# A change to a kernel

A Trainium2 kernel in raw Bass. Each change is traced through the code before it is run; then its result is given, and at the end why.

## The inputs

From the reference program:

~~~python
kernel_name = 'mk_adaln_ffn_d1_seqx_r4_7a4c13'
~~~

The reference program's inputs, by name, type and shape:

~~~text
x: float32 [32, 256, 256]
fside_BxSxS_0: float32 [32, 256, 256]
itok_B_0_5: int32 [32]
L0_cond_braak_embed: float32 [6, 256]
L0_ffn_norm_w: float32 [256]
L0_ffn_w1: float32 [1024, 256]
L0_ffn_w3: float32 [1024, 256]
L0_ffn_w2: float32 [256, 1024]
L0_ffn_gate_w: float32 [8, 256]
L0_ffn_a1: float32 [8, 16, 256]
L0_ffn_b1: float32 [8, 1024, 16]
L0_ffn_a3: float32 [8, 16, 256]
L0_ffn_b3: float32 [8, 1024, 16]
L0_ffn_a2: float32 [8, 16, 1024]
L0_ffn_b2: float32 [8, 256, 16]
~~~

## The kernel

This version passes the check below. Parts that the changes do not touch are left out, as marked.

~~~python
from contextlib import ExitStack
import concourse.bass as bass
from concourse import mybir
from concourse.alu_op_type import AluOpType as ALU
F32 = mybir.dt.float32
F32R = mybir.dt.float32r
BF16 = mybir.dt.bfloat16
I32 = mybir.dt.int32
ACT = mybir.ActivationFunctionType
AXIS = mybir.AxisListType
P = 128
BATCH, S, D = 32, 256, 256
F, E, R = 1024, 8, 16
STAGES = 6
ER = E * R
SC = S // P
DC = D // P
FC = F // P
TILE = 512
KT = TILE // P
TILES = BATCH * S // TILE
# ... lines 22 to 24 left out
RING = 4
# ... lines 26 to 28 left out
def adaln_moe_ffn(nc, x, side, itok, embed, norm_w, w1, w3, w2, gate_w, a1, b1, a3, b3, a2, b2, out):
    ctx = ExitStack()
    with ctx:
        def sem(name):
            return ctx.enter_context(nc.semaphore(name))
        def sems(name, n):
            return [sem(f"{name}{k}") for k in range(n)]
# ... lines 36 to 42 left out
        ident = sb(ctx, "ident", [P, P])
# ... lines 44 to 47 left out
        w2T = split("w2T", [P, FC, D])
# ... lines 49 to 55 left out
        gateT = sb(ctx, "gateT", [P, DC, E])
# ... lines 57 to 75 left out
        gate_in = sb(ctx, "gate_in", [E, D])
        nw = sb(ctx, "nw", [P, DC])
        bias = sb(ctx, "bias", [P, SC, BATCH])
# ... lines 79 to 82 left out
        GATE = slice(P, P + E)
        early = ExitStack()
        w1_in = sb(early, "w1_in", [P, FC, D])
        w3_in = sb(early, "w3_in", [P, FC, D])
        w2_in = sb(early, "w2_in", [P, DC, F])
        b1_in = sb(early, "b1_in", [P, E, FC * R])
        b3_in = sb(early, "b3_in", [P, E, FC * R])
        b1_by_j = sb(early, "b1_by_j", [P, FC, E, R])
        b3_by_j = sb(early, "b3_by_j", [P, FC, E, R])
        a1_in = sb(early, "a1_in", [ER, D])
        a3_in = sb(early, "a3_in", [ER, D])
        a2_in = sb(early, "a2_in", [ER, F])
        b2_in = sb(early, "b2_in", [P, DC, E, R])
        x_in = [sb(early, f"x_in{k}", [P, SC, D]) for k in range(RING)]
        kv = [sb(early, f"kv{k}", [P, SC, D]) for k in range(RING)]
        q = [sb(early, f"q{k}", [P, SC, D]) for k in range(2)]
        qT = [split(f"qT{k}", [P, DC * S], early) for k in range(2)]
        kT = [split(f"kT{k}", [P, DC * S], early) for k in range(2)]
        prob = [sb(early, f"prob{k}", [P, SC, S]) for k in range(2)]
        value = [split(f"value{k}", [P, SC, D], early) for k in range(2)]
        probT = [split(f"probT{k}", [P, SC * S], early) for k in range(2)]
        oT = [sb(early, f"oT{k}", [P, DC, SC, O_STRIDE]) for k in range(2)]
        gram_diag = sb(early, "gram_diag", [P, SC, P])
        embed_in = sb(early, "embed_in", [STAGES, S])
        itok_in = sb(early, "itok_in", [STAGES, BATCH], I32)
        itok_f = sb(early, "itok_f", [STAGES, BATCH])
        stage_hot = sb(early, "stage_hot", [STAGES, BATCH])
        early.close()
        late = ctx
        t_in = [sb(late, f"t_in{k}", [P, 2, DC, S]) for k in range(2)]
        t_scaled = sb(late, "t_scaled", [P, DC, TILE])
        t_hi = [sb(late, f"t_hi{k}", [P, DC, TILE], F32R) for k in range(2)]
        t_lo = [sb(late, f"t_lo{k}", [P, DC, TILE], F32R) for k in range(2)]
# ... lines 116 to 137 left out
        x_out = [sb(late, f"x_out{k}", [P, KT, D]) for k in range(2)]
        const_ready = sem("const_ready")
        stage_loaded = sem("stage_loaded")
# ... lines 141 to 146 stand in the diff
        b2_loaded = sem("b2_loaded")
        b_loaded = sem("b_loaded")
        stage_ready = sem("stage_ready")
        gate_wT_ready = sem("gate_wT_ready")
        gate_w_copied = sem("gate_w_copied")
        b_ordered = sem("b_ordered")
        wT_ready = sem("wT_ready")
        w_hi_ready = sem("w_hi_ready")
# ... lines 155 to 162 stand in the diff
        qkT_lo_ready = sem("qkT_lo_ready")
        scores_ready = sem("scores_ready")
        max_ready = sem("max_ready")
        prob_ready = sem("prob_ready")
        value_hi_ready = sem("value_hi_ready")
        value_lo_ready = sem("value_lo_ready")
# ... lines 169 to 177 left out
        t_stored = sems("t_stored", 2)
# ... lines 179 to 184 left out
        tile_loaded = sems("tile_loaded", 2)
        x_loaded = sems("x_loaded", 2)
        out_stored = sems("out_stored", 2)
# ... lines 188 to 192 left out
        v_ready = sem("v_ready")
        v_hi_ready = sem("v_hi_ready")
        v_lo_ready = sem("v_lo_ready")
# ... lines 196 to 222 left out
        def f32(ap):
            return ap.bitcast(F32)
        jobs = []
# ... lines 226 to 228 left out
        jobs.append(([(128 * (2 * c + w), 128, a13_in[w][:, c * P:(c + 1) * P], ER)
                      for c in range(DC) for w in range(2)],
                     [(256 * c, 256, a13T[0][:, c].rearrange("p w e -> p (w e)"),
                       a13T[1][:, c].rearrange("p w e -> p (w e)"), nw_at(c)) for c in range(DC)]))
        for src, dst in ((w1_in, w1T), (w3_in, w3T)):
            for c in range(DC):
                for j0 in range(0, FC, 4):
# ... lines 236 to 253 stand in the diff
                         [(0, 512, a2T[0][:, j0:j0 + 4].rearrange("p j e -> p (j e)"),
                           a2T[1][:, j0:j0 + 4].rearrange("p j e -> p (j e)"), 1.0)]))
        B2_JOB = len(jobs)
        jobs.append(([(128 * c, 128, b2_in[:, c].rearrange("p e r -> p (e r)"), P) for c in range(DC)],
# ... lines 258 to 280 stand in the diff
        y_bank, sa_bank, ba_bank = (bank[4], bank[5]), bank[6], bank[7]
        @block.sync
        def _(sp):
            x_rows = x.rearrange("b (h p) d -> (b h) p d", p=P)
# ... lines 285 to 298 stand in the diff
                             "p (d h) s -> p d h s", d=DC), oT[c % 2][:, :, :, 0:P]
                             ).then_inc(t_stored[c % 2], 16)
            def store_rows(r):
                sp.wait_ge(rows_copied, r + 1)
                cols = bass.ds(GCOLS * r, GCOLS)
                sp.dma_start(hot_scratch[:, :, cols].rearrange("w e c n -> (w e) c n"), hot_rows[:, :]
# ... lines 305 to 326 stand in the diff
                             ).then_inc(b2_loaded, 16)
            for c in range(1, ROWS_STEP):
                step(c)
            def load_t(c):
                par = c % 2
                sp.dma_start(t_in[par][:, :, :, :].rearrange("p b c s -> p b (c s)"),
                             t_seqs[bass.ds(2 * c, 2)].rearrange("b p n -> p b n")
                             ).then_inc(tile_loaded[par], 16)
            def load_masks(c):
                par, cols = c % 2, bass.ds(KT * c, KT)
                for w, dst in enumerate((mask1, mask_d)):
                    rows = hot_scratch[w, :, cols].rearrange("e k n -> e (k n)").unsqueeze(1)
                    sp.dma_start(dst[par][:, :], rows.to_broadcast([E, R, TILE])).then_inc(tile_loaded[par], 16)
            def load_scales(c):
                par, cols = c % 2, bass.ds(KT * c, KT)
                for w, dst in enumerate((rho, rstd)):
                    row = scale_scratch[w, cols].rearrange("k n -> (k n)")
                    sp.dma_start(dst[par][:, :], row.partition_broadcast(P)).then_inc(tile_loaded[par], 16)
            def load_tile(c):
                sp.wait_ge(z_lo_ready, c - 1)
                load_t(c)
                sp.wait_ge(rows_stored, 32 * (c // 2 + 1))
                load_masks(c)
                load_scales(c)
            def load_tile_part(k):
                c = k // 3
                if k == 0:
                    sp.wait_ge(wT_ready, JOBS)
                    for p in range(2):
                        sp.wait_ge(t_stored[p], 32)
                    load_t(c)
                    store_rows(0)
                if k == 1:
                    sp.wait_ge(rows_stored, 32)
# ... lines 361 to 369 left out
            def load_x(c):
                sp.dma_start(x_out[c % 2][:, :, :],
                             x_rows[bass.ds(KT * c, KT)].rearrange("k p d -> p k d")
                             ).then_inc(x_loaded[c % 2], 16)
            def store_out(c):
                half = KT // 2
                for ready, k in ((out_a_ready, 0), (out_b_ready, half)):
                    sp.wait_ge(ready, c + 1)
                    sp.dma_start(out_rows[bass.ds(KT * c + k, half)].rearrange("k p d -> p k d"),
                                 x_out[c % 2][:, k:k + half, :]).then_inc(out_stored[c % 2], 16)
            def last_store_out(c):
                for k in range(KT):
                    sp.wait_ge(out_block_ready, k + 1)
# ... lines 383 to 395 stand in the diff
            load_x(0)
            load_x(1)
            def tile(c, routes=False):
# ... lines 399 to 405 left out
            for c in range(1, TILES - 1):
                tile(c, routes=c in ROUTE_TILES)
            store_out(TILES - 2)
            last_store_out(TILES - 1)
            stored(TILES - 2)
            sp.wait_ge(out_stored[(TILES - 1) % 2], 32 * (TILES // 2 - 1) + 16 * KT)
        @block.gpsimd
        def _(pool):
            nc.gpsimd.memset(ident[:, :], 0.0).then_inc(const_ready, 1)
            pool.wait_ge(const_ready, 1)
            nc.gpsimd.affine_select(out=ident[:, :], in_=ident[:, :], compare_op=ALU.not_equal, fill=1.0,
                                    base=0, pattern=[[-1, P]], channel_multiplier=1).then_inc(const_ready, 1)
            nc.gpsimd.iota(rank_key[:, :], pattern=[[-1, E]], base=E, channel_multiplier=0,
# ... lines 419 to 421 left out
            def value_low(c):
                pool.wait_ge(value_hi_ready, c + 1)
                hi, lo = value[c % 2]
                nc.gpsimd.tensor_tensor(lo[:, :, :], kv[c % RING][:, :, :], f32(hi[:, :, :]), ALU.subtract
                                        ).then_inc(value_lo_ready, 1)
# ... lines 427 to 433 stand in the diff
                last.then_inc(q_ready, 1)
            def place_gate(k):
                pool.wait_ge(gate_w_copied, 1)
                for dc in range(DC):
                    last = nc.gpsimd.tensor_copy(oT[k][:, dc, :, GATE],
# ... lines 439 to 449 stand in the diff
                nc.gpsimd.tensor_tensor(t_lo[c % 2][:, :, :], t_scaled[:, :, :], f32(t_hi[c % 2][:, :, :]),
                                        ALU.subtract).then_inc(t_lo_ready, 1)
            for c in range(BATCH):
# ... lines 453 to 455 left out
                if c in B_STEPS:
                    src, dst = ((b1_in, b1_by_j), (b3_in, b3_by_j))[c - B_STEPS[0]]
                    pool.wait_ge(b_loaded, 16 * B_LOADS)
                    nc.gpsimd.tensor_copy(dst[:, :, :, :].rearrange("p j e r -> p e j r"),
# ... lines 460 to 466 stand in the diff
                half = x_out[c % 2][:, KT // 2:KT, :]
# ... lines 468 to 486 stand in the diff
        def _(act):
            def weight_high(n):
                act.wait_ge(wT_ready, n + 1)
                for col, cols, hi, lo, scale in jobs[n][1]:
                    last = nc.scalar.activation(hi, w_bank[n % 2][:, col:col + cols], ACT.Copy, scale=scale)
                last.then_inc(w_hi_ready, 1)
            def qk_high(c):
# ... lines 494 to 501 stand in the diff
                act.wait_ge(max_ready, c + 1)
                for h in range(SC):
                    last = nc.scalar.activation(prob[c % 2][:, h, :], score_bank[:, h * S:(h + 1) * S], ACT.Exp,
                                                bias=neg_max[c % 2][:, h:h + 1],
                                                accum_out=row_sum[:, SC * c + h:SC * c + h + 1])
                last.then_inc(prob_ready, 1)
            def probT_high(c):
                act.wait_ge(probT_ready, c + 1)
                nc.scalar.activation(probT[c % 2][0][:, :], probT_bank[:, :], ACT.Copy).then_inc(probT_hi_ready, 1)
            def copy_oT(c):
# ... lines 512 to 514 left out
                nc.scalar.activation(oT[c % 2][:, :, :, 0:P].rearrange("p d h s -> p (d h) s"),
                                     o_bank[:, :].rearrange("p (n s) -> p n s", s=P), ACT.Copy).then_inc(oT_copied, 1)
# ... lines 517 to 519 left out
            def copy_rows(r, src, first=False):
# ... lines 521 to 523 left out
                nc.scalar.activation(hot_rows[:, :], src[:, 0:P], ACT.Copy)
                nc.scalar.activation(scale_rows[:, :], src[0:2 * GCOLS, P:2 * P], ACT.Copy).then_inc(rows_copied, 1)
            def step(c, jobs_here=False):
                if c + 1 < BATCH:
                    qk_high(c + 1)
                if jobs_here and c > 0:
                    weight_high(jobs_of(c)[0])
# ... lines 531 to 534 left out
                if jobs_here and c == 0:
                    weight_high(jobs_of(c)[0])
                    weight_high(jobs_of(c)[1])
                probT_high(c)
                if jobs_here and c > 0:
# ... lines 540 to 551 stand in the diff
                    exp_gap(0)
            def t_high(c):
# ... lines 554 to 560 stand in the diff
                nc.scalar.activation(silu_a[j % 2][:, :], h1_bank[j % 2][:, :], ACT.Silu).then_inc(silu_a_ready, 1)
            def second_silu(c, j):
                act.wait_ge(h1_second, chunk_no(c, j) + 1)
                nc.scalar.activation(silu_b[:, :], h1_bank[j % 2][:, :], ACT.Silu).then_inc(silu_b_ready, 1)
            def down_high(c, j, buffer_used=True):
# ... lines 566 to 569 left out
                nc.scalar.activation(br_hi[j % 2][:, :], act_br[j % 2][:, :], ACT.Copy).then_inc(br_hi_ready, 1)
                act.wait_ge(act_s_ready, n + 1)
                nc.scalar.activation(s_hi[j % 2][:, :], act_s[j % 2][:, :], ACT.Copy).then_inc(s_hi_ready, 1)
            def z_high(c):
                act.wait_ge(z_ready, c + 1)
                nc.scalar.activation(z_hi[:, :], z_a[:, :], ACT.Copy).then_inc(z_hi_ready, 1)
            def last_z_high(c):
                for h in range(2):
                    act.wait_ge(z_ready, c + h + 1)
                    cols = slice(h * TILE // 2, (h + 1) * TILE // 2)
                    nc.scalar.activation(z_hi[:, cols], z_a[:, cols], ACT.Copy).then_inc(z_hi_ready, 1)
            def scale_y(c):
                act.wait_ge(y_ready, 2 * c + 2)
                act.wait_ge(rt_ready, c + 1)
                for k in range(KT // 2, KT):
                    last = nc.scalar.activation(y_scaled[:, k - KT // 2, :], y_bank[1][:, (k % 2) * D:(k % 2 + 1) * D],
# ... lines 586 to 600 stand in the diff
                for j in range(1, FC):
                    first_silu(c, j)
                    if j == 2 and not first:
# ... lines 604 to 617 left out
            copy_rows(0, row_bank, first=True)
            for c in range(ROWS_STEP, BATCH):
# ... lines 620 to 622 left out
            end = TILES - 1
            for c in range(TILES):
# ... lines 625 to 628 left out
        def _(dve):
# ... lines 630 to 636 left out
            nc.vector.tensor_copy(bias[:, :, :].rearrange("p h b -> p (h b)"), bias_bank[:, 0:SC * BATCH]
                                  ).then_inc(bias_copied, 1)
            dve.wait_ge(bias_copied, 1)
            def weight_low(n):
                dve.wait_ge(w_hi_ready, n + 1)
                for col, cols, hi, lo, scale in jobs[n][1]:
                    last = nc.vector.scalar_tensor_tensor(lo, w_bank[n % 2][:, col:col + cols], scale, f32(hi),
# ... lines 644 to 658 stand in the diff
                nc.vector.tensor_reduce(neg_max[c % 2][:, :], score_bank[:, :].rearrange("p (h t) -> p h t", h=SC),
                                        AXIS.X, ALU.max, negate=True).then_inc(max_ready, 1)
            def probT_low(c):
                dve.wait_ge(probT_hi_ready, c + 1)
                nc.vector.tensor_tensor(probT[c % 2][1][:, :], probT_bank[:, :], f32(probT[c % 2][0][:, :]),
                                        ALU.subtract).then_inc(probT_lo_ready, 1)
            def keep_gate(c):
                dve.wait_ge(gate_ready, c + 1)
                cols = bass.ds(SC * c, SC)
                halves = gate_bank[:, 0:SC * GATE_STRIDE].rearrange("p (h n) -> p h n", h=SC)
                for h in range(SC):
                    nc.vector.scalar_tensor_tensor(gram_diag[:, h, :], halves[:, h, 0:P], 1.0 / D, ident[:, :],
                                                   ALU.mult, ALU.mult, accum_out=mean_sq[:, SC * c + h:SC * c + h + 1])
# ... lines 672 to 677 left out
            def bcast(ap):
                return ap.unsqueeze(2).to_broadcast([P, GCOLS, E])
            rank = rank_key[:, :].unsqueeze(1).to_broadcast([P, GCOLS, E])
# ... lines 681 to 687 left out
            def route_copy(r):
                cols = bass.ds(GCOLS * r, GCOLS)
# ... lines 690 to 694 left out
                link(r, 2, nc.vector.tensor_tensor(g_z[:, :], mean_sq[:, cols], g_eps[:, :], ALU.add))
# ... lines 696 to 698 left out
            def route_rest(r):
                link(r, 8, nc.vector.scalar_tensor_tensor(g_logits[:, :, :], g_hot1[:, :, :], -3.0e38,
                                                          g_logits[:, :, :], ALU.mult, ALU.add))
# ... lines 702 to 704 left out
            def route_hots(r, first=False):
# ... lines 706 to 708 left out
                link(r, 15, nc.vector.tensor_tensor(hots[:, 1].rearrange("p e c -> p c e"), g_hot2[:, :, :], g_hot1[:, :, :], ALU.subtract))
# ... lines 710 to 731 left out
            def route_gap(r):
                link(r, 27, nc.vector.tensor_tensor(g_t[:, :], g_top2[:, :], g_top1[:, :], ALU.subtract))
                nc.vector.tensor_tensor(g_t[:, :], g_t[:, :], scales[:, 1], ALU.mult).then_inc(gap_ready, 1)
            def route_weight(r):
                dve.wait_ge(rho_ready, r + 1)
                link(r, 28, nc.vector.tensor_scalar(g_y[:, :], scales[:, 0], 1.0, None, ALU.add))
                link(r, 29, nc.vector.reciprocal(g_y[:, :], g_y[:, :]))
                link(r, 30, nc.vector.tensor_scalar(w_first[:, bass.ds(GCOLS * r, GCOLS)], g_y[:, :], 1.0, None, ALU.mult))
            def scale_t(c, dc):
# ... lines 741 to 743 left out
                if dc == DC - 1:
# ... lines 745 to 749 left out
            def load_weight(c, buffer_used=True):
# ... lines 751 to 753 left out
                nc.vector.tensor_scalar(rt[c % 2][:, :], w_first[:, bass.ds(KT * c, KT)], 1.0, None,
# ... lines 755 to 782 left out
            def step(c, jobs_here=False):
                row_max(c)
                if c + 1 < BATCH:
                    qk_low(c + 1)
                if jobs_here and c > 0:
# ... lines 788 to 793 stand in the diff
                probT_low(c)
                if jobs_here and c > 0:
                    weight_low(jobs_of(c)[1])
# ... lines 797 to 810 stand in the diff
            def first_act(c, j):
                dve.wait_ge(h3_first, chunk_no(c, j) + 1)
# ... lines 813 to 815 left out
            def second_act(c, j):
# ... lines 817 to 826 left out
                nc.vector.tensor_tensor(act_s[j % 2][:, :], act_a[j % 2][:, :], act_br[j % 2][:, :], ALU.add
                                        ).then_inc(act_s_ready, 1)
            def down_low(c, j):
                n = chunk_no(c, j)
                dve.wait_ge(br_hi_ready, n + 1)
                nc.vector.tensor_tensor(br_lo[j % 2][:, :], act_br[j % 2][:, :], f32(br_hi[j % 2][:, :]), ALU.subtract)
                dve.wait_ge(s_hi_ready, n + 1)
                nc.vector.tensor_tensor(s_lo[j % 2][:, :], act_s[j % 2][:, :], f32(s_hi[j % 2][:, :]), ALU.subtract
                                        ).then_inc(down_in_ready, 1)
            def last_mask_z(c):
# ... lines 837 to 840 left out
                for h, cols in enumerate(halves):
# ... lines 842 to 845 left out
                    nc.vector.tensor_tensor(z_a[:, cols], z_a[:, cols], z_b[:, cols], ALU.add).then_inc(z_ready, 1)
                for h, cols in enumerate(halves):
                    dve.wait_ge(z_hi_ready, c + h + 1)
                    nc.vector.tensor_tensor(z_lo[:, cols], z_a[:, cols], f32(z_hi[:, cols]), ALU.subtract
                                            ).then_inc(z_lo_ready, 1)
            def mask_z(c):
# ... lines 852 to 857 left out
                nc.vector.tensor_tensor(z_a[:, :], z_a[:, :], z_b[:, :], ALU.add).then_inc(z_ready, 1)
                dve.wait_ge(z_hi_ready, n)
                nc.vector.tensor_tensor(z_lo[:, :], z_a[:, :], f32(z_hi[:, :]), ALU.subtract).then_inc(z_lo_ready, 1)
            def add_residual(c, half, ready):
                dve.wait_ge(y_ready, 2 * c + half + 1)
                dve.wait_ge(x_loaded[c % 2], 16 * (c // 2 + 1))
                for h in range(KT // 2):
                    k = half * KT // 2 + h
                    last = nc.vector.scalar_tensor_tensor(x_out[c % 2][:, k, :], y_bank[half][:, h * D:(h + 1) * D],
                                                          rt[c % 2][:, k:k + 1], x_out[c % 2][:, k, :],
                                                          ALU.mult, ALU.add)
                last.then_inc(ready, 1)
            def last_add_residual(c):
                dve.wait_ge(x_loaded[c % 2], 16 * (c // 2 + 1))
                for k in range(KT):
                    dve.wait_ge(y_ready, 2 * c + k // 2 + 1)
                    nc.vector.scalar_tensor_tensor(x_out[c % 2][:, k, :], y_bank[k // 2][:, k % 2 * D:(k % 2 + 1) * D],
                                                   rt[c % 2][:, k:k + 1], x_out[c % 2][:, k, :],
                                                   ALU.mult, ALU.add).then_inc(out_block_ready, 1)
            def dve_tile(c, first=False, last=False, routes=False):
                mask_u(c, first)
                if first:
                    keep_gate(BATCH - 2)
# ... lines 881 to 884 left out
                for j in range(1, FC):
# ... lines 886 to 889 left out
                    if j == 1 and first:
                        keep_gate(BATCH - 1)
# ... lines 892 to 908 left out
                    if j == 4 and first:
                        for k in range(2):
                            dve.wait_ge(t_stored[k], 16 * BATCH // 2)
            for c in range(BATCH):
                step(c, c in JOB_STEPS)
            end = TILES - 1
            for c in range(TILES):
# ... lines 916 to 921 left out
        def _(pe):
# ... lines 923 to 926 left out
                return nc.tensor.matmul(dst, w_lo, x_hi, start=False, stop=stop, skip_group_check=not grouped)
            def at(parts, *index):
                return parts[0][index], parts[1][index]
# ... lines 930 to 938 stand in the diff
            for h in range(SC):
                last = nc.tensor.matmul(bias_bank[:, h * BATCH:(h + 1) * BATCH], embed_in[:, h * P:(h + 1) * P],
                                        stage_hot[:, :], start=True, stop=True)
            last.then_inc(bias_ready, 1)
# ... lines 943 to 952 stand in the diff
                    pe.wait_ge(b_ordered, 2)
                if n == W2_JOB:
                    pe.wait_ge(w2_loaded, 16)
                if n == A2_JOB:
                    pe.wait_ge(a2_loaded, 16)
                if n == B2_JOB:
                    pe.wait_ge(b2_loaded, 16 * B2_LOADS)
                if n >= 2:
                    pe.wait_ge(w_lo_ready, n - 1)
                for col, cols, src, rows in jobs[n][0]:
                    last = nc.tensor.transpose(w_bank[n % 2][0:P, col:col + cols], src, ident[0:rows, 0:rows])
                last.then_inc(wT_ready, 1)
            def transpose_seq(src, dst):
                for dc in range(DC):
                    for h in range(SC):
                        last = nc.tensor.transpose(dst[:, dc * S + h * P:dc * S + (h + 1) * P],
                                                   src[:, h, dc * P:(dc + 1) * P], ident[:, :])
                return last
# ... lines 971 to 980 stand in the diff
                pe.wait_ge(qkT_lo_ready, c + 1)
                for h in range(SC):
                    for dc in range(DC):
                        last = product(score_bank[:, h * S:(h + 1) * S],
                                       at(qT[c % 2], ALL, slice(dc * S + h * P, dc * S + (h + 1) * P)),
                                       at(kT[c % 2], ALL, slice(dc * S, (dc + 1) * S)), dc == 0, dc == DC - 1)
                last.then_inc(scores_ready, 1)
            def transpose_prob(c):
                pe.wait_ge(prob_ready, c + 1)
                for tc in range(SC):
                    for h in range(SC):
                        last = nc.tensor.transpose(probT_bank[:, tc * S + h * P:tc * S + (h + 1) * P],
                                                   prob[c % 2][:, h, tc * P:(tc + 1) * P], ident[:, :])
                last.then_inc(probT_ready, 1)
            def attend(c):
                pe.wait_ge(value_lo_ready, c + 1)
                pe.wait_ge(probT_lo_ready, c + 1)
                for dc in range(DC):
                    for tc in range(SC):
                        last = product(o_bank[:, dc * S:(dc + 1) * S],
                                       at(value[c % 2], ALL, tc, slice(dc * P, (dc + 1) * P)),
                                       at(probT[c % 2], ALL, slice(tc * S, (tc + 1) * S)), tc == 0, tc == SC - 1)
                last.then_inc(o_ready, 1)
            def gate(c, first=False):
# ... lines 1005 to 1009 left out
                for h in range(SC):
                    for dc in range(DC):
                        last = nc.tensor.matmul(gate_bank[:, h * GATE_STRIDE:(h + 1) * GATE_STRIDE],
                                                oT[c % 2][:, dc, h, 0:P], oT[c % 2][:, dc, h, 0:GATE.stop],
                                                start=(dc == 0), stop=(dc == DC - 1))
                last.then_inc(gate_ready, 1)
            def transpose_rows(r, dst):
                pe.wait_ge(rho_ready, r + 1)
                nc.tensor.transpose(dst[:, 0:P], hots[:, :, :, :].rearrange("p w e c -> p (w e c)"), ident[:, :])
                nc.tensor.transpose(dst[0:2 * GCOLS, P:2 * P], scales[:, :, :].rearrange("p w c -> p (w c)"),
                                    ident[:, :]).then_inc(rows_ready, 1)
            def step(c, jobs_here=False):
                scores(c)
                if c + 1 < BATCH:
                    transpose_qk(c + 1)
                if jobs_here:
                    weight_job(jobs_of(c)[0])
                if jobs_here and c == 0:
# ... lines 1028 to 1033 stand in the diff
                if jobs_here and c > 0:
                    weight_job(jobs_of(c)[1])
# ... lines 1036 to 1045 stand in the diff
            transpose_rows(0, row_bank)
            for c in range(ROWS_STEP, BATCH):
                step(c)
            def low_rank(c):
                pe.wait_ge(t_lo_ready, c + 1)
                for w, dst in ((0, h1_bank[0]), (1, h3_bank[0])):
                    for dc in range(DC):
                        last = product(dst[:, :], at(a13T, ALL, dc, w), (t_hi[c % 2][:, dc], t_lo[c % 2][:, dc]),
                                       dc == 0, dc == DC - 1)
                last.then_inc(u_ready, 1)
            def first_expert(c, j):
# ... lines 1057 to 1066 stand in the diff
                    pe.wait_ge(v_lo_ready, 4 * c + 4)
                pe.wait_ge(act_a_ready, chunk_no(c, j) + 1)
                f = slice(j * P, (j + 1) * P)
# ... lines 1070 to 1074 left out
            def down_y(c, j):
                pe.wait_ge(down_in_ready, chunk_no(c, j) + 1)
                for k in range(KT):
                    last = product(y_block(k), at((s_hi[j % 2], s_lo[j % 2]), ALL, slice(k * P, (k + 1) * P)),
                                   at(w2T, ALL, j), j == 0 and k % 2 == 0, False, grouped=False)
# ... lines 1080 to 1099 left out
            def pe_tile(c, first=False, last=False, routes=False, routed=False):
# ... lines 1101 to 1106 left out
                if first:
                    gate(BATCH - 2)
                    attend(BATCH - 1)
                else:
# ... lines 1111 to 1117 stand in the diff
                        pe.wait_ge(act_b_ready, n + j - 1)
                    first_expert(c, j)
                    if j == 2 and not first:
                        finish_y(c - 1)
                    second_expert(c, j - 1)
                    if j == 1 and first:
                        gate(BATCH - 1)
# ... lines 1125 to 1129 left out
                    if j == 2:
                        if first:
                            pe.wait_ge(gate_read, BATCH)
# ... lines 1133 to 1146 left out
            end = TILES - 1
            for c in range(TILES):
# ... lines 1149 to 1156 left out
def kernel(**inputs):
# ... lines 1158 to 1162 left out
    for name in _INS:
        a = np.ascontiguousarray(inputs[name])
        arrays[f"in_{name}"] = a
        args.append(nc.dram_tensor(f"in_{name}", a.shape, mybir.dt.from_np(a.dtype), kind="ExternalInput").ap())
    args.append(nc.dram_tensor("out_0", (BATCH, S, D), F32, kind="ExternalOutput").ap())
# ... lines 1168 to 1170 left out
~~~

## The check

Each version is built for the chip and then run in the instruction-level simulator with its race detector on. The run must end, and the outputs must be finite and agree with the reference within bounds. A version can fail by a data race, a semaphore race, a deadlock, NaN or inf, wrong values, a read of memory that it has not written, or a refusal by the build. The simulator fills memory that was never written with NaN and refuses most reads of bytes that still belong to an earlier tile.

## Change 1, to the kernel above

~~~diff
--- before.py
+++ after.py
@@ -141,6 +141,7 @@
         gate_loaded = sem("gate_loaded")
         a13_loaded = sem("a13_loaded")
         w1_loaded = sem("w1_loaded")
+        w1_rest_loaded = sem("w1_rest_loaded")
         w3_loaded = sem("w3_loaded")
         w2_loaded = sem("w2_loaded")
         a2_loaded = sem("a2_loaded")
@@ -155,8 +156,10 @@
         w_lo_ready = sem("w_lo_ready")
         bias_ready = sem("bias_ready")
         bias_copied = sem("bias_copied")
-        seq_loaded = sems("seq_loaded", RING)
+        xs_loaded = sems("xs_loaded", RING)
+        kv_loaded = sems("kv_loaded", RING)
         q_ready = sem("q_ready")
+        kT_ready = sem("kT_ready")
         qkT_ready = sem("qkT_ready")
         qT_hi_ready = sem("qT_hi_ready")
         kT_hi_ready = sem("kT_hi_ready")
@@ -236,18 +239,18 @@
                     jobs.append(([(128 * k, 128, src[:, j0 + k, c * P:(c + 1) * P], P) for k in range(4)],
                                  [(0, 512, dst[0][:, c, j0 * P:(j0 + 4) * P],
                                    dst[1][:, c, j0 * P:(j0 + 4) * P], nw_at(c))]))
+        W2_JOB = len(jobs)
+        for j0 in range(0, FC, 2):
+            jobs.append(([(128 * (2 * k + c), 128, w2_in[:, c, j0 + k:F:FC], P)
+                          for k in range(2) for c in range(DC)],
+                         [(0, 512, w2T[0][:, j0:j0 + 2].rearrange("p j d -> p (j d)"),
+                           w2T[1][:, j0:j0 + 2].rearrange("p j d -> p (j d)"), 1.0)]))
         B_JOB = len(jobs)
         for src, dst in ((b1_by_j, b1T), (b3_by_j, b3T)):
             for j0 in range(0, FC, 4):
                 jobs.append(([(128 * k, 128, src[:, j0 + k].rearrange("p e r -> p (e r)"), P) for k in range(4)],
                              [(0, 512, dst[0][:, j0 * P:(j0 + 4) * P],
                                dst[1][:, j0 * P:(j0 + 4) * P], SCALING)]))
-        W2_JOB = len(jobs)
-        for j0 in range(0, FC, 2):
-            jobs.append(([(128 * (2 * k + c), 128, w2_in[:, c, j0 + k:F:FC], P)
-                          for k in range(2) for c in range(DC)],
-                         [(0, 512, w2T[0][:, j0:j0 + 2].rearrange("p j d -> p (j d)"),
-                           w2T[1][:, j0:j0 + 2].rearrange("p j d -> p (j d)"), 1.0)]))
         A2_JOB = len(jobs)
         for j0 in range(0, FC, 4):
             jobs.append(([(128 * k, 128, a2_in[:, j0 + k:F:FC], ER) for k in range(4)],
@@ -258,23 +261,29 @@
                      [(0, 256, b2T[0][:, :], b2T[1][:, :], SCALING)]))
         JOBS = len(jobs)
         JOBS_PER_STEP = 2
-        JOB_STEPS = range(JOBS // JOBS_PER_STEP)
-        B_STEPS = range(2, 4)
+        HEAD_JOBS = 2
+        JOB_STEPS = range((JOBS - HEAD_JOBS) // JOBS_PER_STEP)
+        B_STEPS = range(3, 5)
         A13_JOB, W1_JOB, W3_JOB = 0, 1, 5
         B_LOADS, STAGE_LOADS, GATE_LOADS, A13_LOADS, B2_LOADS = 2, 2, 2, 2, 2
         ROUTE_STEP = JOB_STEPS[-1] + 1
         TILE_LOADS = 16 * 5
         def jobs_of(c):
-            return range(JOBS_PER_STEP * c, JOBS_PER_STEP * (c + 1))
+            return range(HEAD_JOBS + JOBS_PER_STEP * c, HEAD_JOBS + JOBS_PER_STEP * (c + 1))
         qT_bank, kT_bank, score_bank, probT_bank, o_bank, gate_bank, row_bank, bias_bank = bank
         w_bank = bank[6:8]
         GATE_STRIDE = P + E
+        DVE_BIAS = 4
         ROWS_STEP = ROUTE_STEP + 10
         TILE_STEPS = range(ROWS_STEP + 1, ROWS_STEP + 7)
         T0_STEPS = range(28, 30)
         def group_in(c):
             return c // 2 + 1
         ROUTE_TILES = range(0, TILES - 2, 2)
+        def v_order(c):
+            return (0, 2, 1, 3) if c == 0 else (0, 1, 2, 3)
+        def v_count(c, k):
+            return 4 * c + v_order(c).index(k) + 1
         def chunk_no(c, j=0):
             return FC * c + j
         h1_bank, h3_bank = (bank[0], bank[2]), (bank[1], bank[3])
@@ -285,14 +294,16 @@
             side_rows = side.rearrange("b (h p) d -> (b h) p d", p=P)
             t_seqs = t_scratch.rearrange("(b p) n -> b p n", p=P)
             out_rows = out.rearrange("b (h p) d -> (b h) p d", p=P)
-            def load(c, ring_full=True):
-                slot, i = c % RING, c
-                if ring_full:
-                    sp.wait_ge(value_lo_ready, i - RING + 1)
-                sp.dma_start(x_in[slot][:, :, :], x_rows[bass.ds(SC * i, SC)].rearrange("k p d -> p k d")
-                             ).then_inc(seq_loaded[slot], 16)
-                sp.dma_start(kv[slot][:, :, :], side_rows[bass.ds(SC * i, SC)].rearrange("k p d -> p k d")
-                             ).then_inc(seq_loaded[slot], 16)
+            def load_xs(c):
+                if c >= RING:
+                    sp.wait_ge(q_ready, c - RING + 1)
+                sp.dma_start(x_in[c % RING][:, :, :], x_rows[bass.ds(SC * c, SC)].rearrange("k p d -> p k d")
+                             ).then_inc(xs_loaded[c % RING], 16)
+            def load_kv(c):
+                if c >= RING:
+                    sp.wait_ge(value_lo_ready, c - RING + 1)
+                sp.dma_start(kv[c % RING][:, :, :], side_rows[bass.ds(SC * c, SC)].rearrange("k p d -> p k d")
+                             ).then_inc(kv_loaded[c % RING], 16)
             def store(c):
                 sp.wait_ge(oT_copied, c + 1)
                 sp.dma_start(t_scratch[bass.ds(P * c, P), :].rearrange("p (n s) -> p n s", s=P).rearrange(
@@ -305,22 +316,32 @@
                              ).then_inc(rows_stored, 16)
                 sp.dma_start(scale_scratch[:, cols], scale_rows[:, :]).then_inc(rows_stored, 16)
             def step(c):
-                load(c + 3)
+                if c + 3 < BATCH:
+                    load_kv(c + 3)
+                if c + 4 < BATCH:
+                    load_xs(c + 4)
                 store(c - 1)
-            load(0, ring_full=False)
+            load_xs(0)
+            load_kv(0)
             sp.dma_start(gate_in[:, :], gate_w).then_inc(gate_loaded, 16)
             sp.dma_start(nw[:, :], norm_w.rearrange("(c p) -> p c", p=P),
                          allow_slow_non_contiguous=True).then_inc(gate_loaded, 16)
-            load(1, ring_full=False)
             sp.dma_start(a1_in[:, :], a1.rearrange("e r d -> (e r) d")).then_inc(a13_loaded, 16)
             sp.dma_start(a3_in[:, :], a3.rearrange("e r d -> (e r) d")).then_inc(a13_loaded, 16)
-            sp.dma_start(w1_in[:, :, :], w1.rearrange("(p j) d -> p j d", j=FC)).then_inc(w1_loaded, 16)
-            load(2, ring_full=False)
+            w1_cols = w1.rearrange("(p j) d -> p j d", j=FC)
+            sp.dma_start(w1_in[:, :, 0:P], w1_cols[:, :, 0:P]).then_inc(w1_loaded, 16)
+            load_xs(1)
+            load_kv(1)
+            sp.dma_start(w1_in[:, :, P:2 * P], w1_cols[:, :, P:2 * P]).then_inc(w1_rest_loaded, 16)
+            load_xs(2)
+            load_kv(2)
             sp.dma_start(w3_in[:, :, :], w3.rearrange("(p j) d -> p j d", j=FC)).then_inc(w3_loaded, 16)
-            load(3, ring_full=False)
+            load_xs(3)
+            load_kv(3)
+            sp.dma_start(w2_in[:, :, :], w2.rearrange("(c p) f -> p c f", p=P)).then_inc(w2_loaded, 16)
             sp.dma_start(b1_in[:, :, :], b1.rearrange("e (p j) r -> p e (j r)", j=FC)).then_inc(b_loaded, 16)
             sp.dma_start(b3_in[:, :, :], b3.rearrange("e (p j) r -> p e (j r)", j=FC)).then_inc(b_loaded, 16)
-            sp.dma_start(w2_in[:, :, :], w2.rearrange("(c p) f -> p c f", p=P)).then_inc(w2_loaded, 16)
+            load_xs(4)
             sp.dma_start(a2_in[:, :], a2.rearrange("e r f -> (e r) f")).then_inc(a2_loaded, 16)
             for c in range(DC):
                 sp.dma_start(b2_in[:, c], b2[:, c * P:(c + 1) * P, :].rearrange("e p r -> p e r")
@@ -383,13 +404,11 @@
                     sp.dma_start(out_rows[KT * c + k], x_out[c % 2][:, k, :]).then_inc(out_stored[c % 2], 16)
             def stored(c):
                 sp.wait_ge(out_stored[c % 2], 32 * (c // 2 + 1))
-            for c in range(ROWS_STEP, BATCH - 3):
+            for c in range(ROWS_STEP, BATCH):
                 step(c)
                 if c in TILE_STEPS:
                     load_tile_part(c - TILE_STEPS[0])
-            store(BATCH - 4)
-            for c in range(BATCH - 3, BATCH):
-                store(c)
+            store(BATCH - 1)
             for k in range(2):
                 sp.wait_ge(t_stored[k], 16 * BATCH // 2)
             sp.wait_ge(gate_ready, BATCH)
@@ -427,7 +446,7 @@
             def add_bias(c):
                 pool.wait_ge(q_ready, c)
                 pool.wait_ge(qkT_ready, c - 1)
-                pool.wait_ge(seq_loaded[c % RING], 32 * (c // RING + 1))
+                pool.wait_ge(xs_loaded[c % RING], 16 * (c // RING + 1))
                 for h in range(SC):
                     last = nc.gpsimd.tensor_scalar(q[c % 2][:, h, :], x_in[c % RING][:, h, :],
                                                    bias[:, h, c:c + 1], None, ALU.add)
@@ -439,11 +458,10 @@
                                                  gateT[:, dc, :].unsqueeze(1).to_broadcast([P, SC, E]))
                 last.then_inc(gate_placed, 1)
             def step(c):
-                if 2 <= c < BATCH - 2:
+                if DVE_BIAS <= c + 2 < BATCH:
                     add_bias(c + 2)
                 value_low(c)
                 if c < 2:
-                    add_bias(c + 2)
                     place_gate(c)
             def t_low(c):
                 pool.wait_ge(t_hi_ready, c + 1)
@@ -460,7 +478,7 @@
                                           src[:, :, :].rearrange("p e (j r) -> p e j r", j=FC)
                                           ).then_inc(b_ordered, 1)
             def v_low(c, k):
-                pool.wait_ge(v_hi_ready, 4 * c + k + 1)
+                pool.wait_ge(v_hi_ready, v_count(c, k))
                 nc.gpsimd.tensor_tensor(v_lo[k][:, :], v_full[k][:, :], f32(v_hi[k][:, :]),
                                         ALU.subtract).then_inc(v_lo_ready, 1)
             def add_residual(c):
@@ -468,19 +486,17 @@
                 pool.wait_ge(y_scaled_ready, c + 1)
                 pool.wait_ge(x_loaded[c % 2], 16 * (c // 2 + 1))
                 nc.gpsimd.tensor_tensor(half, y_scaled[:, :, :], half, ALU.add).then_inc(out_b_ready, 1)
-            v_low(0, 0)
-            v_low(0, 1)
-            v_low(0, 2)
-            v_low(0, 3)
+            for k in v_order(0):
+                v_low(0, k)
             t_low(1)
             def tile(c):
-                for k in range(4):
+                for k in v_order(c):
                     v_low(c, k)
                 add_residual(c - 1)
                 t_low(c + 1)
             for c in range(1, TILES - 1):
                 tile(c)
-            for k in range(4):
+            for k in v_order(TILES - 1):
                 v_low(TILES - 1, k)
             add_residual(TILES - 2)
         @block.scalar
@@ -494,8 +510,13 @@
                 act.wait_ge(qkT_ready, c + 1)
                 nc.scalar.activation(qT[c % 2][0][:, :], qT_bank[:, :], ACT.Copy).then_inc(qT_hi_ready, 1)
                 nc.scalar.activation(kT[c % 2][0][:, :], kT_bank[:, :], ACT.Copy).then_inc(kT_hi_ready, 1)
+            def first_qk_high():
+                act.wait_ge(kT_ready, 1)
+                nc.scalar.activation(kT[0][0][:, :], kT_bank[:, :], ACT.Copy).then_inc(kT_hi_ready, 1)
+                act.wait_ge(qkT_ready, 1)
+                nc.scalar.activation(qT[0][0][:, :], qT_bank[:, :], ACT.Copy).then_inc(qT_hi_ready, 1)
             def value_high(c):
-                act.wait_ge(seq_loaded[c % RING], 32 * (c // RING + 1))
+                act.wait_ge(kv_loaded[c % RING], 16 * (c // RING + 1))
                 nc.scalar.activation(value[c % 2][0][:, :, :], kv[c % RING][:, :, :], ACT.Copy
                                      ).then_inc(value_hi_ready, 1)
             def exp(c):
@@ -540,12 +561,14 @@
                     weight_high(jobs_of(c)[1])
             act.dma_start(itok_in[:, :], itok.partition_broadcast(STAGES)).then_inc(stage_loaded, 16)
             act.dma_start(embed_in[:, :], embed).then_inc(stage_loaded, 16)
-            qk_high(0)
+            first_qk_high()
             act.wait_ge(gate_wT_ready, 1)
             for c in range(DC):
-                last = nc.scalar.activation(gateT[:, c, :], row_bank[:, c * E:(c + 1) * E], ACT.Copy,
+                last = nc.scalar.activation(gateT[:, c, :], o_bank[:, c * E:(c + 1) * E], ACT.Copy,
                                             scale=nw_at(c))
             last.then_inc(gate_w_copied, 1)
+            for n in range(HEAD_JOBS):
+                weight_high(n)
             for c in range(ROWS_STEP):
                 step(c, c in JOB_STEPS)
                 if c == ROUTE_STEP + 7:
@@ -554,7 +577,7 @@
                 act.wait_ge(t_scaled_ready, c + 1)
                 nc.scalar.activation(t_hi[c % 2][:, :, :], t_scaled[:, :, :], ACT.Copy).then_inc(t_hi_ready, 1)
             def v_high(c, k):
-                act.wait_ge(v_ready, 4 * c + k + 1)
+                act.wait_ge(v_ready, v_count(c, k))
                 nc.scalar.activation(v_hi[k][:, :], v_full[k][:, :], ACT.Copy).then_inc(v_hi_ready, 1)
             def first_silu(c, j):
                 act.wait_ge(h1_first, chunk_no(c, j) + 1)
@@ -586,15 +609,15 @@
                                                 ACT.Copy, scale=rt[c % 2][:, k:k + 1])
                 last.then_inc(y_scaled_ready, 1)
             def act_tile(c, first=False, last=False, routes=False):
-                v_high(c, 0)
-                v_high(c, 1)
+                v_high(c, v_order(c)[0])
+                v_high(c, v_order(c)[1])
                 if first:
                     copy_oT(BATCH - 1)
                 else:
                     second_silu(c - 1, FC - 1)
                     act.wait_ge(h3_second, chunk_no(c))
-                v_high(c, 2)
-                v_high(c, 3)
+                v_high(c, v_order(c)[2])
+                v_high(c, v_order(c)[3])
                 if not first:
                     down_high(c - 1, FC - 1)
                 first_silu(c, 0)
@@ -644,15 +667,23 @@
                                                           ALU.mult, ALU.subtract)
                 last.then_inc(w_lo_ready, 1)
             def add_first_bias(c):
-                dve.wait_ge(seq_loaded[c], 32)
+                if c >= 2:
+                    dve.wait_ge(qkT_ready, c - 1)
+                dve.wait_ge(xs_loaded[c], 16)
                 for h in range(SC):
-                    last = nc.vector.tensor_scalar(q[c][:, h, :], x_in[c][:, h, :], bias[:, h, c:c + 1], None, ALU.add)
+                    last = nc.vector.tensor_scalar(q[c % 2][:, h, :], x_in[c][:, h, :], bias[:, h, c:c + 1], None, ALU.add)
                 last.then_inc(q_ready, 1)
             def qk_low(c):
                 dve.wait_ge(qT_hi_ready, c + 1)
                 nc.vector.tensor_tensor(qT[c % 2][1][:, :], qT_bank[:, :], f32(qT[c % 2][0][:, :]), ALU.subtract)
                 dve.wait_ge(kT_hi_ready, c + 1)
                 nc.vector.tensor_tensor(kT[c % 2][1][:, :], kT_bank[:, :], f32(kT[c % 2][0][:, :]), ALU.subtract
+                                        ).then_inc(qkT_lo_ready, 1)
+            def first_qk_low():
+                dve.wait_ge(kT_hi_ready, 1)
+                nc.vector.tensor_tensor(kT[0][1][:, :], kT_bank[:, :], f32(kT[0][0][:, :]), ALU.subtract)
+                dve.wait_ge(qT_hi_ready, 1)
+                nc.vector.tensor_tensor(qT[0][1][:, :], qT_bank[:, :], f32(qT[0][0][:, :]), ALU.subtract
                                         ).then_inc(qkT_lo_ready, 1)
             def row_max(c):
                 dve.wait_ge(scores_ready, c + 1)
@@ -788,6 +819,8 @@
                     weight_low(jobs_of(c)[0])
                 if c >= 2:
                     keep_gate(c - 2)
+                if c + 2 < DVE_BIAS:
+                    add_first_bias(c + 2)
                 if jobs_here and c == 0:
                     weight_low(jobs_of(c)[0])
                     weight_low(jobs_of(c)[1])
@@ -797,14 +830,16 @@
                 beside(c)
             add_first_bias(0)
             add_first_bias(1)
-            qk_low(0)
+            first_qk_low()
+            for n in range(HEAD_JOBS):
+                weight_low(n)
             def mask_u(c, first=False):
                 dve.wait_ge(u_ready, c + 1)
                 if first:
                     dve.wait_ge(value_lo_ready, BATCH)
                 else:
                     dve.wait_ge(v_lo_ready, 4 * c)
-                for k in range(4):
+                for k in v_order(c):
                     u = (h1_bank[0], h3_bank[0])[k % 2]
                     m = (mask1, mask_d)[k // 2][c % 2]
                     nc.vector.tensor_tensor(v_full[k][:, :], u[:, :], m[:, :], ALU.mult).then_inc(v_ready, 1)
@@ -930,9 +965,9 @@
             ALL = slice(None)
             def keep_clock(n):
                 for _ in range(n):
-                    nc.tensor.transpose(o_bank[:, 0:P], ident[:, :], ident[:, :])
+                    nc.tensor.matmul(probT_bank[:, 0:P], ident[:, :], ident[:, :], start=True, stop=True)
             pe.wait_ge(const_ready, 2)
-            keep_clock(13)
+            keep_clock(6)
             pe.wait_ge(const_ready, 4)
             pe.wait_ge(stage_loaded, 16 * STAGE_LOADS)
             pe.wait_ge(stage_ready, 2)
@@ -943,10 +978,11 @@
             def weight_job(n):
                 if n == A13_JOB:
                     pe.wait_ge(a13_loaded, 16 * A13_LOADS)
-                    pe.wait_ge(gate_w_copied, 1)
+                if n == W1_JOB:
                     pe.wait_ge(bias_copied, 1)
-                if n == W1_JOB:
                     pe.wait_ge(w1_loaded, 16)
+                if n == W1_JOB + 2:
+                    pe.wait_ge(w1_rest_loaded, 16)
                 if n == W3_JOB:
                     pe.wait_ge(w3_loaded, 16)
                 if n == B_JOB:
@@ -971,10 +1007,11 @@
             def transpose_qk(c):
                 pe.wait_ge(q_ready, c + 1)
                 transpose_seq(q[c % 2], qT_bank)
+                pe.wait_ge(kv_loaded[c % RING], 16 * (c // RING + 1))
                 transpose_seq(kv[c % RING], kT_bank).then_inc(qkT_ready, 1)
             def first_transpose_qk():
-                pe.wait_ge(seq_loaded[0], 32)
-                transpose_seq(kv[0], kT_bank)
+                pe.wait_ge(kv_loaded[0], 16)
+                transpose_seq(kv[0], kT_bank).then_inc(kT_ready, 1)
                 pe.wait_ge(q_ready, 1)
                 transpose_seq(q[0], qT_bank).then_inc(qkT_ready, 1)
             def scores(c):
@@ -1028,6 +1065,8 @@
                     weight_job(jobs_of(c)[1])
                 if c >= 2:
                     gate(c - 2, first=c == 2)
+                if c == 1:
+                    pe.wait_ge(gate_w_copied, 1)
                 if c >= 1:
                     attend(c - 1)
                 transpose_prob(c)
@@ -1036,10 +1075,11 @@
             first_transpose_qk()
             pe.wait_ge(gate_loaded, 16 * GATE_LOADS)
             for c in range(DC):
-                last = nc.tensor.transpose(row_bank[:, c * E:(c + 1) * E], gate_in[:, c * P:(c + 1) * P],
+                last = nc.tensor.transpose(o_bank[:, c * E:(c + 1) * E], gate_in[:, c * P:(c + 1) * P],
                                            ident[0:E, 0:E])
             last.then_inc(gate_wT_ready, 1)
-            keep_clock(8)
+            for n in range(HEAD_JOBS):
+                weight_job(n)
             for c in range(ROWS_STEP):
                 step(c, c in JOB_STEPS)
             pe.wait_ge(w_lo_ready, JOBS)
@@ -1057,10 +1097,12 @@
                 f = slice(j * P, (j + 1) * P)
                 for wT, bT, dst, k, done in ((w1T, b1T, h1_bank[j % 2], 0, h1_first),
                                              (w3T, b3T, h3_bank[j % 2], 1, h3_first)):
+                    if j == 0:
+                        pe.wait_ge(v_ready, v_count(c, k + 2))
                     for dc in range(DC):
                         product(dst[:, :], at(wT, ALL, dc, f), (t_hi[c % 2][:, dc], t_lo[c % 2][:, dc]), dc == 0, False)
                     if j == 0:
-                        pe.wait_ge(v_lo_ready, 4 * c + k + 1)
+                        pe.wait_ge(v_lo_ready, v_count(c, k))
                     product(dst[:, :], at(bT, ALL, f), (v_hi[k][:, :], v_lo[k][:, :]), False, True).then_inc(done, 1)
             def second_expert(c, j):
                 if j == 0:
@@ -1111,7 +1153,6 @@
                     second_expert(c - 1, FC - 1)
                     down_y(c - 1, FC - 2)
                     down_z(c - 1, FC - 2).then_inc(down_done, 1)
-                pe.wait_ge(v_ready, 4 * c + 4)
                 first_expert(c, 0)
                 for j in range(1, FC):
                     if not (first and j == 1):
~~~

### Trace

1. Hunks in order.
- Semaphores: adds `w1_rest_loaded`, `kT_ready`, and `xs_loaded`/`kv_loaded` ×4 each in place of `seq_loaded` ×4.
- Job list: W2 jobs go before B jobs.
- Constants: `HEAD_JOBS=2`, `B_STEPS` 3..4, `DVE_BIAS=4`, `v_order`, `v_count`.
- SP: `load` splits into `load_xs`/`load_kv`; w1 is loaded in column halves; w2 goes ahead of b; `load_xs(4)` joins the prologue; the tail loop reaches BATCH.
- Pool: `add_bias` starts at sequence 4; `v_low` follows the new order.
- ACT: `first_qk_high`; `gateT` is read from `o_bank`; head jobs; `v_high` order.
- DVE: biases 2 and 3; `first_qk_low`; head jobs; `mask_u` order.
- PE: `keep_clock` writes `probT_bank`; `weight_job` waits move; `kT_ready`; a wait at c==1; per-bank `v_ready` waits in `first_expert`, one wait removed.

2. Job numbers. A13 is 0, W1 1..4, W3 5..8, W2 9..12, B 13..16, A2 17..18, B2 19, so `JOBS`=20. (20-2)/2=9 gives steps 0..8, and `jobs_of(0)`=2,3 while `jobs_of(8)`=18,19. Jobs 0 and 1 run in the prologue on PE, ACT and DVE alike. `A13_JOB, W1_JOB, W3_JOB = 0, 1, 5` still match. Every job is issued once.

3. Can a W1 job read columns not yet loaded? The loop is c outer, j0 inner: jobs 1 and 2 read `w1_in[..., 0:P]`, jobs 3 and 4 read the second half. `if n == W1_JOB + 2` waits for `w1_rest_loaded` at n=3. Each half has its own semaphore, so partial increments cannot mix.

4. Weight banks. Job 0 writes `bank[6]` and job 1 writes `bank[7]`, which is `bias_bank`. Job 0 lost the wait on `bias_copied`, but it does not touch bank 7; job 1 has the wait. Bank 6 was `row_bank`, where gate weights used to sit; they now sit in bank 4. Job 2 waits `w_lo_ready` 1 and job 3 waits 2, both from the DVE prologue. Job 4 at step 1 waits 3, from `weight_low(2)` in DVE step 0. ACT and DVE never share the bank, since `weight_low` waits `w_hi_ready` n+1.

5. Is `nw` loaded before job 0 scales with it? ACT waits `gate_wT_ready` first, which PE raises only after `gate_loaded` 32. DVE waits `w_hi_ready` 1, which follows ACT. The order is transitive and complete.

6. `o_bank` overwrite. PE transposes the gate weights into bank 4 and ACT copies them out. The next PE write is `attend(0)` in step 1, and `if c == 1: pe.wait_ge(gate_w_copied, 1)` stands in front of it. ACT reaches that copy after `first_qk_high`, which needs only PE work issued earlier.

7. `keep_clock` is now an fp32 matmul 128×128 into bank 3, `start=True, stop=True`. `ident` is complete at `const_ready` 2. Only PE writes bank 3 until `transpose_prob(0)`, and nobody reads the dummy result. Operands are SBUF and output is PSUM, so it is legal.

8. First qk. PE raises `kT_ready` after the kT transposes, then waits `q_ready` 1 and raises `qkT_ready`. ACT reads bank 1, then bank 0; DVE reads bank 1 after `kT_hi_ready` and bank 0 after `qT_hi_ready`. PE may write bank 0 while ACT or DVE reads bank 1; the Trainium skill's PSUM page says different banks do not collide. `scores(0)` waits `qkT_lo_ready` 1, raised on the last DVE subtraction.

9. Input q. DVE makes 0 and 1 in the prologue, 2 in step 0 (waits `qkT_ready` 1, so q[0] is consumed), 3 in step 1 (waits 2). Pool starts at 4 with `q_ready` 4 and `qkT_ready` 3, so q[0] holding sequence 2 is consumed and DVE's four increments precede Pool's. Last trip: Pool step 29 makes q 31. DVE step 0 waits on PE's first transpose and a load issued without a wait, so no cycle forms. Pool's read of `bias` follows through `q_ready`.

10. x ring. `load_xs(4)` waits `q_ready` 1: the only reader of x_in[0], DVE's bias add, is done. `load_xs(5)` waits 2; `load_xs(31)` at SP step 27 waits 28. Targets are 16 for 0..3, 32 for 4..7, up to 128 for 28..31, one DMA each. A new DMA on a slot follows the reader that waited for the former count, so one transfer at a time is in flight per semaphore, as the Trainium skill's DMA page asks.

11. kv ring: who reads kv[0] before `load_kv(4)`? The SP wait is `value_lo_ready` 1, covering Pool and ACT. PE's read of kv[0] is covered because ACT passed `act.wait_ge(qkT_ready, 1)` in `first_qk_high` before `value_high(0)`. For c=10, `qk_high(10)` in ACT step 9 precedes `value_high(10)`. PE now waits on `kv_loaded` for its own read. Sequence 31 is loaded at SP step 28.

12. SP tail. Steps 1..31 store 0..30, then `store(BATCH - 1)` stores 31. Could SP block a needed load? At the start, `load_xs(4)` needs `q_ready` 1, whose sources are `load_xs(0)`, Pool's constants, the ACT-queue stage loads, PE's bias matmul and DVE; none needs a2 or b2. At step c, `load_kv(c+3)` needs value c-1 and `store(c-1)` needs oT c-1, both before sequence c+3 is demanded at PE step c+2.

13. B ordering. Pool orders b at c=3 and 4; job 13 is PE step 5 and waits `b_ordered` 2. Pool's values through 4 do not need PE step 5. `b_loaded` DMAs precede SP's blocking `load_xs(4)`. W2 at step 3 waits `w2_loaded`; A2 at step 7 and B2 at step 8 keep their waits.

14. Routing. `ROUTE_STEP` becomes 9 and `ROWS_STEP` 19. Group 0 needs sequences 0..3, whose `keep_gate(3)` is at step 5. `transpose_rows` uses bank 6 after `w_lo_ready` 20. Tile loads at 20..25 follow `wT_ready` 20. The body of `beside` is left out.

15. v order. At c=0 the order is 0,2,1,3. `first_expert(0,0)` waits `v_ready` 2 (products 0 and 2, the readers of bank 0), then `v_lo_ready` 1; for bank 1 it waits `v_ready` 4 and `v_lo_ready` 3. At c=5: 23 then `v_lo` 21; 24 then 22. While PE writes bank 0, `mask_u` may still read bank 1 only. DVE, ACT and Pool follow the same order, so counts name the right buffer. `second_expert` j=0 still waits `v_lo_ready` 4c+4.

16. Does the removed `v_ready` 4c+4 wait protect anything else? DVE work before `mask_u` is ordered by the first replacement wait. `v_hi[2]` at c=0 is now written before `copy_oT(31)`. The late addresses of the v buffers are left out; early `value[1]` and `probT[1]` begin near 93 KB and 101 KB, while t buffers, masks, scales and v buffers sum to about 66 KB. That suggests no overlap but does not prove it. For c≥1, ACT's order is unchanged and `h3_second` still guards v_hi[2], v_hi[3].

17. Weighing. No printed access is left unordered, no wait exceeds its increments, and no cycle appears. The riskiest new access is the PE write to bank 0 in `first_expert` while `mask_u` is unfinished; `pe.wait_ge(v_ready, v_count(c, k + 2))` closes it. What remains is unseen layout and the body of `beside`. The forecast is a pass.

Verdict before the run: it passes the check (chance of passing: 86 in 100).

### Result

The version passed the check.

## Why change 1 passed

A near version failed with a semaphore race:

~~~text
SemaphoreRace: PE (I-6185) waits for semaphore $104 w1_loaded >= 16, which can be met by SP (I-58) (incremented it to 16) and also by SP (I-61) (incremented it to 32): on hardware the wait may pass after either.
~~~

From that version to this one (the hunks that bear on the fault; 13 others are left out):

~~~diff
--- before.py
+++ after.py
@@ -142,4 +142,5 @@
         a13_loaded = sem("a13_loaded")
         w1_loaded = sem("w1_loaded")
+        w1_rest_loaded = sem("w1_rest_loaded")
         w3_loaded = sem("w3_loaded")
         w2_loaded = sem("w2_loaded")
@@ -330,5 +333,5 @@
             load_xs(1)
             load_kv(1)
-            sp.dma_start(w1_in[:, :, P:2 * P], w1_cols[:, :, P:2 * P]).then_inc(w1_loaded, 16)
+            sp.dma_start(w1_in[:, :, P:2 * P], w1_cols[:, :, P:2 * P]).then_inc(w1_rest_loaded, 16)
             load_xs(2)
             load_kv(2)
@@ -969,5 +983,5 @@
                     pe.wait_ge(w1_loaded, 16)
                 if n == W1_JOB + 2:
-                    pe.wait_ge(w1_loaded, 32)
+                    pe.wait_ge(w1_rest_loaded, 16)
                 if n == W3_JOB:
                     pe.wait_ge(w3_loaded, 16)
~~~

The most fragile spot is the split of the `w1` load. The two column-half DMAs of `w1_in` are issued from SP with no wait between them, and PE starts job 1 once the first half is in.

In the near version both halves did `.then_inc(w1_loaded, 16)`. PE waited for 16 at `W1_JOB` and for 32 at `W1_JOB + 2`. The message says the wait `w1_loaded >= 16` can be met by SP (I-58), which takes it to 16, and by SP (I-61), which takes it to 32. These are likely the two half loads.

The deciding rule is the message's: a wait must not be satisfiable by an increment it did not count that is ordered neither after the wait nor after the increments it counted. The Trainium skill's DMA page gives the chip side. A DMA's 16 is a sum of per-engine increments, so two DMAs in flight on one semaphore can reach 16 before the first has landed. Job 1 could then transpose stale columns of `0:P` (not run).

Here the second half does `.then_inc(w1_rest_loaded, 16)`, and job 3, the first reader of columns `P:2 * P`, has `pe.wait_ge(w1_rest_loaded, 16)`. Each semaphore now has one increment and one target. `xs_loaded` and `kv_loaded` are reused, but a slot's next load waits on a reader that already waited for the former count.

The trace in hindsight. The forecast was right. Step 3 decided it: jobs 1 and 2 read `0:P`, jobs 3 and 4 the rest, and "Each half has its own semaphore". Step 10 closes the same risk for the x ring. Step 17 instead ranked the `first_expert` write to bank 0 as riskiest; its wait is real, but no run shown removes it.

Step 16's "begin near 93 KB and 101 KB" holds in units of 1000 bytes. With two 2 KiB parts per split buffer, the printed early shapes put the start of `value[1]` at 91 KiB (93,184 bytes) and `probT[1]` at 99 KiB (101,376 bytes) from the early base.

Step 16 guessed the late layout, step 14 left `beside` open, and step 11 rested on the unprinted place of `value_high`. The pass settles these for the simulator only.

To carry over. When one load is split into two DMAs so that a consumer can start after the first, check that no wait for the first part's count can also be met by increments of the second while both are in flight.
